# A change to a kernel

A Trainium2 kernel in raw Bass. Each change is traced through the code before it is run; then its result is given, and at the end why.

## The inputs

From the reference program:

~~~python
kernel_name = 'mk_vit_tower_d2_tok_img256_r4_e4b103'
~~~

The reference program's inputs, by name, type and shape:

~~~text
x: float32 [4, 3, 224, 224]
L0_tok_ln1_g: float32 [192]
L0_tok_ln1_b: float32 [192]
L0_tok_W1: float32 [192, 64]
L0_tok_b1: float32 [64]
L0_tok_ln2_g: float32 [64]
L0_tok_ln2_b: float32 [64]
L0_tok_Wp1: float32 [64, 64]
L0_tok_bp1: float32 [64]
L0_tok_lnp_g: float32 [64]
L0_tok_lnp_b: float32 [64]
L0_tok_Wp2: float32 [64, 64]
L0_tok_bp2: float32 [64]
L0_attn_wq: float32 [64, 64]
L0_attn_wk: float32 [64, 64]
L0_attn_wv: float32 [64, 64]
L0_attn_wa: float32 [64, 128]
L0_attn_wg: float32 [64, 64]
L0_attn_wo: float32 [64, 64]
L0_attn_gn_weight: float32 [64]
L0_attn_gn_bias: float32 [64]
L0_attn_bias: float32 [64]
L0_ffn_sW1: float32 [64, 64]
L0_ffn_sb1: float32 [64]
L0_ffn_sW2: float32 [64, 128]
L0_ffn_sb2: float32 [128]
L0_ffn_sW3: float32 [128, 64]
L0_ffn_sb3: float32 [64]
L0_ffn_eW1: float32 [4, 64, 128]
L0_ffn_eb1: float32 [4, 128]
L0_ffn_eW2: float32 [4, 128, 64]
L0_ffn_eb2: float32 [4, 64]
L0_ffn_eW3: float32 [4, 64, 64]
L0_ffn_eb3: float32 [4, 64]
L0_ffn_gW: float32 [64, 4]
L0_ffn_gb: float32 [4]
L1_attn_Q: float32 [8, 32, 64]
L1_attn_K: float32 [8, 32, 64]
L1_attn_VO: float32 [8, 64, 64]
L1_ffn_router_w: float32 [8, 64]
L1_ffn_w1: float32 [8, 64, 64]
L1_ffn_b1: float32 [8, 64]
L1_ffn_w2: float32 [8, 64, 64]
L1_ffn_b2: float32 [8, 64]
~~~

## The kernel

This version passes the check below. Parts that the changes do not touch are left out, as marked.

~~~python
from contextlib import ExitStack
import numpy as np
import concourse.bass as bass
from concourse import mybir
from concourse.alu_op_type import AluOpType as ALU
F32 = mybir.dt.float32
F32R = mybir.dt.float32r
ACT = mybir.ActivationFunctionType
AX = mybir.AxisListType
B, C, IMG, PS = 4, 3, 224, 8
NP = IMG // PS
TOK = NP * NP
HALF = TOK // 2
HCOL = NP // 2
D = 64
FEAT = C * PS * PS
KF = FEAT // 2
REP = 3
EPS = 1e-5
T = 112
NT = TOK // T
REST = HALF % T
OROWS = D + REST
HEADS, R = 8, 32
HG = 4
NH = B * HEADS
LEAD = 14
HEAD_HALVES = 2 * NT
RING = 3
E0, E1 = 4, 8
PAIRS = E1 // 2
GT = 98
NGT = HALF // GT
# ... lines 34 to 39 stand in the diff
        self.n, self.reg = start, 0
    def one(self):
        self.n += 1
        return 1
# ... lines 44 to 48 left out
    before = {t: t.n for t in per}
# ... lines 50 to 57 left out
TABLE_A = [("ident", 128), ("w1_t", FEAT), ("c64", D), ("ln1_g", 2), ("ln1_b", 2), ("b1", 1),
# ... lines 59 to 77 left out
def build(nc, x, table_a, table_b, out):
    ctx = ExitStack()
    with ctx:
        def sem(name):
            return ctx.enter_context(nc.semaphore(name))
        def sb(stack, name, shape, dt=F32):
            return stack.enter_context(nc.sbuf_tensor(name, shape, dt))
        wb = sb(ctx, "wb", [128, WIDTH_B])
        H = sb(ctx, "H", [128, B, HALF])
        xhat = sb(ctx, "xhat", [128, B, HALF])
        eps = sb(ctx, "eps", [128, 1])
# ... lines 89 to 95 stand in the diff
        mT = sb(ctx, "mT", [2 * NT, T], F32R)
        reg1 = ExitStack()
        state = sb(reg1, "state", [128, B, HALF])
        act = sb(reg1, "act", [128, B, HALF])
# ... lines 100 to 129 left out
        QKH = sb(reg1, "QKH", [128, 2, B * 2, TOK], F32R)
        QKL = sb(reg1, "QKL", [128, 2, B * 2, TOK], F32R)
        reg2 = ExitStack()
        wa = sb(reg2, "wa", [128, WIDTH_A])
        XF = sb(reg2, "XF", [D, B, TOK])
        sq = sb(reg2, "sq", [128, B, HALF])
# ... lines 136 to 151 stand in the diff
        sqm = sb(reg1, "sqm", [128, B, HALF])
        rsm = sb(reg1, "rsm", [128, HALF])
        wT1 = sb(reg1, "wT1", [96, B, HALF], F32R)
        mb2r = sb(reg1, "mb2r", [96, 2, 128], F32R)
# ... lines 156 to 162 left out
        P = ctx.enter_context(nc.psum_tensor("P", [128, 8, 512], F32))
        def bank(n, w=HALF):
            return P[:, n, 0:w]
        def A(name, rows=128):
            lo, hi = COLS_A[name]
            return wa[0:rows, lo:hi]
        def Bt(name, rows=128):
            lo, hi = COLS_B[name]
            return wb[0:rows, lo:hi]
        def col(name, n=0, rows=128):
# ... lines 173 to 179 left out
        pixels_in, wa_in, wb_in = sem("pixels_in"), sem("wa_in"), sem("wb_in")
        xf_in = [sem(f"xf_in{b}") for b in range(B)]
        vec_step, act_step = sem("vec_step"), sem("act_step")
        pair_full, pair_done, turned_full, turned_done = sem("pair_full"), sem("pair_done"), sem("turned_full"), sem("turned_done")
        gate_full, gate_used, base_ready = sem("gate_full"), sem("gate_used"), sem("base_ready")
        out_full, out_done = sem("out_full"), sem("out_done")
        w1_full, w1_ready, wp1_full, wp1_ready = sem("w1_full"), sem("w1_ready"), sem("wp1_full"), sem("wp1_ready")
        eps_set, woy_ready, sel0_ready, sel1_ready = sem("eps_set"), sem("woy_ready"), sem("sel0_ready"), sem("sel1_ready")
        stats_ready, sd_ready, xn_ready = sem("stats_ready"), sem("sd_ready"), sem("xn_ready")
        turned, xT_ready, patch_full, t0_done = sem("turned"), sem("xT_ready"), sem("patch_full"), sem("t0_done")
        vo_full, vb_ready = sem("vo_full"), sem("vb_ready")
        bias_in, bias_full, rows0_cleared = sem("bias_in"), sem("bias_full"), sem("rows0_cleared")
        means_set, copied, rstd_full = sem("means_set"), sem("copied"), sem("rstd_full")
        centred, squared, var_full, rstd_ready, normed = (sem("centred"), sem("squared"), sem("var_full"),
                                                          sem("rstd_ready"), sem("normed"))
        main_full, silu_ready, h0_ready = sem("main_full"), sem("silu_ready"), sem("h0_ready")
        h_ready = sem("h_ready")
        rows_cleared, logits_read = sem("rows_cleared"), sem("logits_read")
        logits_out, logits_turned = sem("logits_out"), sem("logits_turned")
        logits_full, expo_in, expo_out, gates_ready = (sem("logits_full"), sem("expo_in"), sem("expo_out"),
                                                       sem("gates_ready"))
        hid_full, hid_done = sem("hid_full"), sem("hid_done")
        wbc_full, wbc_done, moe_full = sem("wbc_full"), sem("wbc_done"), sem("moe_full")
        qk_full, qk_hi, qk_lo = sem("qk_full"), sem("qk_hi"), sem("qk_lo")
        qk_raw, pool_hi, qk_split = sem("qk_raw"), sem("pool_hi"), sem("qk_split")
# ... lines 205 to 210 stand in the diff
        st_full, exp_done, av_done, ctx_done = sem("st_full"), sem("exp_done"), sem("av_done"), sem("ctx_done")
        proj_full, proj_done = sem("proj_full"), sem("proj_done")
        added, summed, join_full = sem("added"), sem("summed"), sem("join_full")
        stored = [sem(f"stored{b}") for b in range(B)]
        block = ctx.enter_context(nc.Block())
# ... lines 216 to 218 left out
        XV_BANK = 7
# ... lines 220 to 225 left out
        MAX_BANKS, SCORE_BANK, OUT_BANK = (0, 1, 2, 6), 3, 7
        CTX_AT = 2
        CTX_BANK = SCORE_BANK + CTX_AT
        MAX_ROWS, FIRST_ROWS = (MAX_BANKS[3], 0), (XV_BANK, 0)
        OUT_AT = (3, 5)
        EARLY, LAST = range(B - 1), B - 1
# ... lines 232 to 276 left out
        def score_bank(j):
            return SCORE_BANK + j % RING
# ... lines 279 to 304 left out
        rows = out.rearrange("b (k i h j cd) d -> b i k h j (cd d)", k=REP, i=NP, h=2, j=OJ)
        BY_ACT = {(1, 1): range(REP), (2, 1): range(1), (B - 1, 1): range(REP)}
        def store(queue, b, j, copies):
            queue.wait_ge(out_done, 2 * b + 2)
            for k in copies:
                queue.dma_start(rows[b, :, k, :, j, :], OT[j * NP:(j + 1) * NP, b, :, :]).then_inc(stored[b], 16)
        @block.sync
        def _(sync):
# ... lines 313 to 316 left out
            sync.dma_start(wa[:, EARLY_A:WIDTH_A], table_a[:, EARLY_A:WIDTH_A]).then_inc(wb_in, 16)
            sync.dma_start(wb[:, :], table_b).then_inc(wb_in, 16)
            def features_in(b):
                sync.wait_ge(normed, 4 * ATT + b + 1)
                for h in range(2):
                    sync.dma_start(XF[:, b, h * HALF:(h + 1) * HALF],
                                   xhat[h * D:(h + 1) * D, b, :]).then_inc(xf_in[b], 16)
            def fill_stacks(i, s, queries=0, keys=0):
                rows = slice(s * R, (s + 1) * R)
                if queries:
                    sync.wait_ge(qk_lo, queries)
                for dst, src in ((Qs[0:R, s, :], QKH[rows, 0, i, :]), (Qs[R:2 * R, s, :], QKH[rows, 0, i, :]),
                                 (Qs[2 * R:3 * R, s, :], QKL[rows, 0, i, :])):
                    sync.dma_start(dst.bitcast(F32), src.bitcast(F32)).then_inc(slot_in[s], 16)
                if keys:
                    sync.wait_ge(qk_lo, keys)
                for dst, src in ((Ks[0:R, s, :], QKH[rows, 1, i, :]), (Ks[R:2 * R, s, :], QKL[rows, 1, i, :]),
                                 (Ks[2 * R:3 * R, s, :], QKH[rows, 1, i, :])):
                    sync.dma_start(dst.bitcast(F32), src.bitcast(F32)).then_inc(slot_in[s], 16)
# ... lines 336 to 341 stand in the diff
                    sync.dma_start(Qs[96 + r:97 + r, s, :].bitcast(F32), mT[r * NT:(r + 1) * NT, :].bitcast(F32)).then_inc(mrow_in[s], 16)
            features_in(0)
            fill_stacks(0, 0, queries=2, keys=4)
            fill_stacks(0, 1)
# ... lines 346 to 349 left out
            sync.wait_ge(xv_done, 1)
            sync.wait_ge(vb_ready, 1)
            fill_values(0, 0, 0)
            rows_to_stack(0, 0)
# ... lines 354 to 359 stand in the diff
                    fill_stacks(i + 1, s)
# ... lines 361 to 366 stand in the diff
                heads(2 * b + 1, b + 1, 0)
            sync.wait_ge(qk_split, 4)
            repeat(sync, 0, B - 1, {}, image)
            heads(2 * B - 2, B - 1, 1)
# ... lines 371 to 380 left out
        def _(scalar):
# ... lines 382 to 417 left out
            def rstd(dst, variance, small):
                nc.scalar.activation(dst, variance, ACT.Ln, bias=small).then_inc(act_step, steps.one())
                scalar.wait_ge(act_step, steps.now())
                nc.scalar.activation(dst, dst, ACT.Exp, scale=-0.5).then_inc(rstd_ready, 1)
            def norm(S):
                if S != TOK2:
                    nc.scalar.preload_act_table_set(LN_EXP)
                for b in range(B):
# ... lines 426 to 428 left out
                    rows = state[:, b, :] if S == TOK2 else xhat[:, b, :] if S == MOE0 else rows_bank(S, b)
# ... lines 430 to 460 left out
            for b in range(B + 1):
# ... lines 462 to 482 left out
                if b == 2:
                    nc.scalar.preload_act_table_set(LN_EXP)
                    scalar.wait_ge(var_full, ATT + 1)
                    rstd(rs[0:R, :], P[0:R, 4, 0:HALF], eps[0:R, :])
            def project_high(n):
                q, g = QK_ORDER[n]
                for h in range(2):
                    scalar.wait_ge(qk_full, 2 * n + h + 1)
                    nc.scalar.activation(QKH[:, q, g, h * HALF:(h + 1) * HALF], bank(FIRST_RING[n % 2][h]), ACT.Copy)\
                      .then_inc(qk_hi, 1)
            def project_raw(b, n):
                q, g = QK_ORDER[n]
                m = RAW.index((b, n))
                for h in range(2):
                    scalar.wait_ge(qk_full, 8 * b + 2 * n + h + 1)
                    nc.scalar.activation(QKL[:, q, 2 * b + g, h * HALF:(h + 1) * HALF].bitcast(F32),
                                         bank(raw_banks(m)[h]), ACT.Copy).then_inc(qk_raw, 1)
# ... lines 500 to 507 stand in the diff
                scalar.wait_ge(centred, 4 * (ATT - GATE) + b + 1)
                nc.scalar.activation(sq[:, b, :], bank(3 + b), ACT.Square).then_inc(squared, 1)
            scalar.wait_ge(var_full, ATT + 2)
            rstd(rs[:, :], bank(7), eps[:, :])
# ... lines 512 to 514 left out
            def max_rows(i, s, place):
                n, at = place
                scalar.wait_ge(turn_full, 4 * i + s + 1)
                nc.scalar.activation(mT[:, :], P[0:2 * NT, n, at:at + T], ACT.Copy).then_inc(turn_done, 1)
            for j in range(LEAD):
                if j == 8:
                    max_rows(0, 0, FIRST_ROWS)
                for kind, *at in BETWEEN.get(j, ()):
                    if kind == "qk":
                        project_raw(*at)
                    else:
# ... lines 526 to 533 stand in the diff
                if not first:
                    scalar.wait_ge(proj_full, n)
                nc.scalar.activation(CT[:, :], bank(CTX_BANK), ACT.Copy).then_inc(ctx_done, 1)
            def half_distance(k):
                n = slice(0, NROWS) if k == 0 else slice(NROWS, None)
                scalar.wait_ge(expo_in, 4 + k)
                nc.scalar.activation(gate1.e21[:, n], gate1.d21[:, n], ACT.Tanh, scale=-0.5).then_inc(expo_out, 1)
            def four_heads(i, first=False, final=False):
                for s in range(4):
# ... lines 543 to 546 left out
                    for u in range(NT):
# ... lines 548 to 563 left out
            def gelu(m):
                scalar.wait_ge(pair_full, m + 1)
                n = hidden_pair(m)
                nc.scalar.activation(g1[:, m // PAIRS, m % PAIRS, :, :], P[:, n:n + 2, 0:HALF], ACT.Gelu,
                                     bias=Bt("mb1")[:, m % PAIRS:m % PAIRS + 1]).then_inc(pair_done, 1)
# ... lines 569 to 576 left out
            def rows_out_of(b, part):
                c0, c1 = OUT_PARTS[part]
                scalar.wait_ge(out_full, 2 * b + part + 1)
                nc.scalar.activation(OT[:, b, :, :].rearrange("p h (c d) -> p h c d", d=D)[:, :, c0:c1, :],
                                     P[0:OJ * NP, block_bank(b, part), 0:(c1 - c0) * 128].rearrange("p (c h d) -> p h c d", h=2, d=D),
                                     ACT.Copy).then_inc(out_done, 1)
# ... lines 583 to 591 left out
        def _(pool):
            pool.wait_ge(t0_done, GROUPS)
            nc.gpsimd.memset(gate0.wsp[:, :, :].bitcast(F32), 0.0).then_inc(rows0_cleared, 1)
            for m, (b, n) in enumerate(RAW):
                for q, g in (QK_ORDER[n],):
                    for h in range(2):
                        k = 2 * m + h
                        cols = (slice(None), q, 2 * b + g, slice(h * HALF, (h + 1) * HALF))
                        pool.wait_ge(qk_raw, k + 1)
                        nc.gpsimd.tensor_copy(QKH[cols], QKL[cols].bitcast(F32)).then_inc(pool_hi, 1)
                        pool.wait_ge(pool_hi, k + 1)
                        nc.gpsimd.tensor_tensor(QKL[cols], QKL[cols].bitcast(F32), QKH[cols].bitcast(F32), ALU.subtract)\
                          .then_inc(qk_split, 1)
            def add_head(b, h):
                pool.wait_ge(proj_done, HEADS * b + h + 1)
                if h == 0:
                    nc.gpsimd.tensor_copy(OUT[:, b, :], part[:, 0, :]).then_inc(added, 1)
# ... lines 609 to 619 stand in the diff
            for b in EARLY:
                base(b)
            add_head(B - 1, HEADS - 2)
            base(LAST)
        @block.tensor
        def _(pe):
            def mm(dst, lhsT, rhs, start=True, stop=True, **more):
                return nc.tensor.matmul(dst, lhsT, rhs, start=start, stop=stop, **more)
# ... lines 628 to 634 left out
            def turn(g, p):
                pe.wait_ge(xn_ready, g + 1)
                for q in range(4):
                    for k in range(2):
                        last = mm(P[0:KF, 2 * p + k, q * T:(q + 1) * T], xn[:, p, q, k * KF:(k + 1) * KF], A("ident", T)[:, 0:T])
# ... lines 640 to 661 left out
            def norm(S, source=None, count=None, meanwhile=None):
                if source is not None:
                    for b in range(B):
                        pe.wait_ge(source, count(b))
                        mm(bank(b), Bt("center"), H[:, b, :]).then_inc(centred, 1)
# ... lines 667 to 674 left out
                for b in range(B):
                    if S != TOK2:
                        pe.wait_ge(copied, B * (S - POOL3) + b + 1)
                    rows = slice(b * R, (b + 1) * R)
                    mm(rstd_bank(S, b), spread[rows, :], rstd_buf(S)[rows, :]).then_inc(rstd_full, 1)
            pe.wait_ge(wb_in, 32)
            def centred_weights():
# ... lines 682 to 686 left out
                mm(P[:, 2, 128:256], A("wo_t"), Bt("center")).then_inc(wp1_full, 1)
# ... lines 688 to 701 left out
            for b in range(B):
                pe.wait_ge(normed, 4 * TOK2 + b + 1)
                mm(bank(b), wp1g[:, :], xhat[:, b, :]).then_inc(main_full, 1)
# ... lines 705 to 737 left out
                    last = nc.tensor.transpose(P[0:GT, 4, ct * 128:(ct + 1) * 128], gate.lt[:, ct * GT:(ct + 1) * GT], Bt("ident"))
# ... lines 739 to 756 left out
            def shared_first(b):
                mm(bank(bank_of(("s1", b), 0)), A("sw1"), xhat[:, b, :]).then_inc(hid_full, 1)
            def first_layer(b, amid=None):
                for e in range(E0):
                    if e == ROWS_AT and amid is not None:
                        amid()
                    for h in range(2):
                        n, rows = bank_of(("l1", b, e, h), 0), slice(h * D, (h + 1) * D)
                        mm(bank(n), ew1[rows, e, :], xhat[rows, b, :]).then_inc(hid_full, 1)
# ... lines 766 to 776 left out
            def broadcast_gate(sel, rows, n):
                if n >= 2:
                    pe.wait_ge(wbc_done, n - 1)
                mm(bank(WBC_BANKS[n % 2]), sel, rows).then_inc(wbc_full, 1)
            qk = A("qk").rearrange("p (q g h n) -> p q g h n", q=2, g=2, h=2)
            def project_pair(b, n):
                q, g = QK_ORDER[n]
                for h in range(2):
# ... lines 785 to 795 left out
                    rows = slice(h * D, (h + 1) * D)
                    mm(bank(banks[h]), qk[rows, q, g, h, :], xhat[rows, b, :]).then_inc(qk_full, 1)
            def centre(b):
# ... lines 799 to 801 left out
                mm(bank(max(4, 3 + b)), Bt("center"), H[:, b, :]).then_inc(centred, 1)
# ... lines 803 to 809 left out
            def spread_rstd(images, ready):
                pe.wait_ge(rstd_ready, ready)
                for b in images:
                    pe.wait_ge(copied, B * (ATT - POOL3) + b + 1)
                    rows = slice(b * R, (b + 1) * R)
                    mm(bank(max(4, 3 + b)), spread[rows, :], rs[rows, :]).then_inc(rstd_full, 1)
# ... lines 816 to 824 left out
            for b in range(B):
                second_layer(b, 1)
                pe.wait_ge(hid_done, HID["s1", b] + 1)
                for h in range(2):
                    rows = slice(h * D, (h + 1) * D)
                    mm(bank(bank_of(("s2", b, h), 0)), sw2[rows, h, :], s1[rows, :]).then_inc(hid_full, 1)
# ... lines 831 to 846 left out
                for part in range(2):
                    mm(bank(7), eb3r[:, part, :], wT0[:, :], part == 0, False, skip_group_check=True)
                for h in range(2):
                    mm(P[h * D:(h + 1) * D, 7, 0:HALF], A("sw3"), s2[:, h, :], False, False, skip_group_check=True)
# ... lines 851 to 855 left out
                for m in range(E0):
# ... lines 857 to 860 left out
                    last = mm(P[h * D:(h + 1) * D, 7, 0:HALF], ew3[:, m // 2, :], h2[:, m // 2, h, :], False,
                              m // 2 == E0 // 2 - 1, skip_group_check=True)
                last.then_inc(moe_full, 1)
            centre(2)
            centre(3)
            variances(range(B), 7)
            for n in range(2, 4):
                project_pair(0, n)
            spread_rstd(range(1, B), ATT + 2)
            def turn_values(b):
                pe.wait_ge(xf_in[b], 32)
# ... lines 872 to 886 stand in the diff
                    pe.wait_ge(slot_in[s], 96 * (i + 1))
                if back is not None:
                    pe.wait_ge(max_done, half - back + 1)
                mm(P[0:T, bank_, 0:HALF], Qs[0:96, s, t * T:(t + 1) * T], Ks[0:96, s, c * HALF:(c + 1) * HALF]).then_inc(max_full, 1)
            def max_turn(i, s, place):
                n, at = place
                pe.wait_ge(mhl_ready, 4 * i + s + 1)
                nc.tensor.transpose(P[0:2 * NT, n, at:at + T], mhl[:, :].bitcast(F32), Bt("ident", T)[:, 0:T]).then_inc(turn_full, 1)
            def score_half(i, s, u, c, first):
                k = HEAD_HALVES * (4 * i + s) + 2 * u + c
                j = 2 * u + c
                if u == 0 and c == 0:
                    pe.wait_ge(mrow_in[s], 32 * (i + 1))
                if j == CTX_AT and not (first and s == 0):
# ... lines 901 to 919 stand in the diff
                    pe.wait_ge(ctx_done, n + 1)
                    if not first:
                        pe.wait_ge(proj_done, n)
                    for k in range(2):
# ... lines 924 to 931 left out
            def join(b, n):
                if b in EARLY:
                    pe.wait_ge(max_done, HEAD_HALVES * NH)
# ... lines 935 to 937 left out
                for k in range(HALF // T):
                    for h in range(2):
                        mm(P[h * D:(h + 1) * D, n, k * T:(k + 1) * T], OUT[0:T, b, (2 * k + h) * D:(2 * k + h + 1) * D],
                           Bt("ident", T)[:, 0:T])
                for h in range(2):
                    own = slice(h * D, h * D + REST)
                    last = mm(P[h * D:(h + 1) * D, n, HALF - REST:HALF], OUT[own, b, (NT - 1) * D:NT * D], Bt("ident")[own, own])
                last.then_inc(join_full, 1)
            def centre_rows(b, n):
                pe.wait_ge(h_ready, 2 * B + b + 1)
                mm(bank(n), Bt("center"), H[:, b, :]).then_inc(centred, 1)
# ... lines 949 to 955 left out
            def spread_rows(images, n):
                pe.wait_ge(rstd_ready, FIRST_ROUND + (LAST in images))
                for b in images:
                    rows = slice(0, R) if b == LAST else slice(b * R, (b + 1) * R)
                    mm(bank(n + b % B if b != LAST else n), spread[rows, :], rsm[rows, :]).then_inc(rstd_full, 1)
# ... lines 961 to 966 left out
            def turn_router(images, n):
                rows = len(images) * R
# ... lines 969 to 973 left out
            def four_heads(i, first=False, final=False):
                for s in range(4):
                    ahead, more = (i + (s >= 2), (s + 2) % 4), not (final and s >= 2)
                    for u in range(NT):
                        if final and s == 2 and u in (0, 2, 4):
                            join(u // 2, u // 2)
                        if final and s == 3:
                            if u == 0:
                                spread_rows(EARLY, 0)
                            elif u == 2:
                                router(EARLY, 0)
                            elif u == 4:
# ... lines 986 to 995 left out
                                max_half(*ahead, u, c, max_bank(j), last_max(j))
                            score_half(i, s, u, c, first)
                    if final and s == 2:
                        for b in EARLY:
# ... lines 1000 to 1009 stand in the diff
                if j == 8:
                    pe.wait_ge(xv_done, 2)
                    max_turn(0, 0, FIRST_ROWS)
                for c in range(2):
                    max_half(0, j // 7, j % 7, c, (2 * j + c + 1) % RING, RING if j > 1 or (j, c) == (1, 1) else None)
# ... lines 1015 to 1019 left out
            pe.wait_ge(xv_done, B)
# ... lines 1021 to 1024 left out
            mw1 = Bt("mw1").rearrange("p (e n) -> p e n", e=PAIRS)
            mw2 = Bt("mw2").rearrange("p (e n) -> p e n", e=PAIRS)
            def hidden_layer(m):
                if m == 0:
                    pe.wait_ge(logits_read, 1)
                if m == 1:
                    pe.wait_ge(exp_done, HEAD_HALVES * NH)
# ... lines 1032 to 1035 left out
                for h in range(2):
                    rows = slice(h * D, (h + 1) * D)
# ... lines 1038 to 1076 left out
            pe.wait_ge(ctx_done, NH)
# ... lines 1078 to 1125 left out
        def _(vector):
            steps = Tally()
            def own():
# ... lines 1129 to 1133 left out
            nc.vector.memset(Ks[96:98, :, :].bitcast(F32), 1.0).then_inc(ones_set, 1)
# ... lines 1135 to 1175 left out
            def norm(S, between=None):
                for b in squared_by_vector(S):
                    wait_centred(vector, S, b)
                    nc.vector.tensor_tensor(square_buf(S)[:, b, :], state[:, b, :], state[:, b, :], ALU.mult).then_inc(squared, 1)
# ... lines 1180 to 1194 left out
                for b in range(B):
# ... lines 1196 to 1198 left out
                    nc.vector.tensor_tensor((act if S == GATE else xhat)[:, b, :], (state if S == TOK2 else xhat)[:, b, :],
                                            rstd_bank(S, b), ALU.mult).then_inc(normed, 1)
            def weights():
# ... lines 1202 to 1208 left out
                nc.vector.tensor_scalar(ycol[:, :], col("gn_w"), 0.0, col("gn_b"), ALU.mult, ALU.add).then_inc(vec_step, steps.one())
                own()
                nc.vector.tensor_tensor(biasc[:, 0:1], biasc[:, 0:1], P[:, 0, 0:1], ALU.add).then_inc(wp1_ready, 1)
                nc.vector.tensor_scalar(woy[:, :], A("wo"), ycol[:, :], None, ALU.mult)
                nc.vector.tensor_scalar(woyc[:, :], P[:, 2, 128:256], ycol[:, :], None, ALU.mult).then_inc(woy_ready, 1)
            def later_operands():
                vector.wait_ge(vo_full, 1)
                for h in range(2):
                    part_ = slice(h * D, (h + 1) * D)
                    at = h * (D + 1)
                    nc.vector.tensor_copy(VB[part_, :, at:at + D], P[part_, 5, 0:HEADS * D].rearrange("p (e d) -> p e d", d=D))
                    last = nc.vector.tensor_copy(VB[part_, :, at + D], wa[part_, COLS_A["e63"][0]:COLS_A["e63"][1]].broadcast_to([D, HEADS]))
# ... lines 1221 to 1223 left out
                split_weights(eb3r[:, 0, :], eb3r[:, 1, :], A("eb3", 96)).then_inc(sel0_ready, 1)
            vector.wait_ge(wb_in, 32)
            own()
            nc.vector.tensor_copy(means[:, 0:2], Bt("mean")[:, 0:128:D]).then_inc(vec_step, steps.one())
# ... lines 1228 to 1233 stand in the diff
            def tokenizer_out():
                for b in range(B):
                    vector.wait_ge(main_full, B + b + 1)
                    nc.vector.tensor_scalar(H[:, b, :], main_bank(GATE, b), col("bp2"), None, ALU.add).then_inc(h0_ready, 1)
            def gate_out():
                vector.wait_ge(h0_ready, B)
                for b in range(B):
                    vector.wait_ge(main_full, 3 * B + b + 1)
                    nc.vector.scalar_tensor_tensor(H[:, b, :], main_bank(MOE0, b), col("abias"), H[:, b, :], ALU.add, ALU.add)\
# ... lines 1243 to 1245 left out
            def tt(o, a, b_, op):
                nc.vector.tensor_tensor(o, a, b_, op).then_inc(vec_step, steps.one())
                own()
            def reduce(o, a, op):
                nc.vector.tensor_reduce(o, a, AX.X, op).then_inc(vec_step, steps.one())
                own()
# ... lines 1252 to 1254 left out
            def gating():
                N, E = B * NGT * 2, E0
# ... lines 1257 to 1263 left out
                nc.vector.tensor_tensor(gate.dif, gate.a[:, :, :], over(gate.m), ALU.subtract).then_inc(expo_in, 1)
                vector.wait_ge(expo_in, 1)
                nc.vector.scalar_tensor_tensor(gate.s1[:, :, :], gate.dif, 0.0, idx, ALU.is_equal, ALU.mult)                  .then_inc(vec_step, steps.one())
# ... lines 1267 to 1269 left out
                nc.vector.scalar_tensor_tensor(gate.p[:, :, :], gate.s1[:, :, :], -1e30, gate.dif, ALU.mult, ALU.add)                  .then_inc(vec_step, steps.one())
                own()
                nc.vector.tensor_reduce(gate.d21, gate.p[:, :, :], AX.X, ALU.max).then_inc(expo_in, 1)
# ... lines 1273 to 1279 left out
                nc.vector.scalar_tensor_tensor(gate.d21, gate.e21, -1.0, gate.v1[:, :], ALU.add, ALU.mult).then_inc(expo_in, 1)
# ... lines 1281 to 1284 left out
                nc.vector.tensor_scalar(gate.v1[:, :], gate.e21, 0.5, 0.5, ALU.mult, ALU.add).then_inc(vec_step, steps.one())
                nc.vector.tensor_scalar(gate.v2[:, :], gate.e21, -0.5, 0.5, ALU.mult, ALU.add).then_inc(vec_step, steps.one())
# ... lines 1287 to 1295 left out
                nc.vector.tensor_tensor(lo, w, hi.bitcast(F32), ALU.subtract).then_inc(gates_ready, 1)
            copy_logits(gate0, 1)
            gating()
            def times_gate(n, buf):
                vector.wait_ge(wbc_full, n + 1)
                nc.vector.tensor_tensor(buf, bank(WBC_BANKS[n % 2]), buf, ALU.mult).then_inc(wbc_done, 1)
            for b in range(B):
# ... lines 1303 to 1307 left out
                if b == 0:
                    vector.wait_ge(centred, 4 * (ATT - GATE) + 1)
                    nc.vector.tensor_copy(xhat[:, 0, :], bank(4)).then_inc(copied, 1)
                    vector.wait_ge(copied, B * (ATT - POOL3) + 1)
                    nc.vector.tensor_tensor(sq[:, 0, :], xhat[:, 0, :], xhat[:, 0, :], ALU.mult).then_inc(squared, 1)
                elif b == 1:
                    vector.wait_ge(rstd_full, B * ATT + 1)
                    nc.vector.tensor_tensor(xhat[:, 0, :], xhat[:, 0, :], bank(4), ALU.mult).then_inc(normed, 1)
# ... lines 1316 to 1321 left out
            for b in range(1, B):
                vector.wait_ge(squared, B * ATT + b + 1)
                nc.vector.tensor_copy(xhat[:, b, :], bank(3 + b)).then_inc(copied, 1)
            for b in range(1, B):
                vector.wait_ge(rstd_full, B * ATT + b + 1)
                nc.vector.tensor_tensor(xhat[:, b, :], xhat[:, b, :], bank(3 + b), ALU.mult).then_inc(normed, 1)
            def row_max(i, s, t, c, n):
                vector.wait_ge(max_full, HEAD_HALVES * (4 * i + s) + 2 * t + c + 1)
                nc.vector.tensor_reduce(mx[:, s % 2, c, t:t + 1], bank(n)[0:T, :], AX.X, ALU.max)\
                  .then_inc(max_done, 1)
            def minus_max(i, s, turns):
# ... lines 1333 to 1337 left out
                nc.vector.tensor_scalar(mhl[:, 0:NT], mxf[:, :], -1.0, None, ALU.mult).then_inc(vec_step, steps.one())
                own()
                nc.vector.scalar_tensor_tensor(mhl[:, NT:2 * NT], mxf[:, :], -1.0, mhl[:, 0:NT].bitcast(F32),
                                               ALU.mult, ALU.subtract).then_inc(mhl_ready, 1)
            def divide(i, s, first=False):
# ... lines 1343 to 1350 left out
                nc.vector.tensor_tensor(part[:, s % 3, :].rearrange("p (t d) -> p t d", d=D), got[:, :, 0:D],
                                        zi[:, :].unsqueeze(2).broadcast_to([OROWS, NT, D]), ALU.mult).then_inc(proj_done, 1)
# ... lines 1353 to 1373 left out
            def operands():
                nc.vector.tensor_copy(sel1r[:, :, :, :], Bt("sel1", 96).rearrange("p (e h n) -> p e h n", e=PAIRS, h=2))\
                  .then_inc(sel1_ready, 1)
                split_weights(mb2r[:, 0, :], mb2r[:, 1, :], Bt("mb2", 96)).then_inc(sel1_ready, 1)
            def join_rows(b, n):
                vector.wait_ge(join_full, b + 1)
                nc.vector.tensor_tensor(H[:, b, :], bank(n), H[:, b, :], ALU.add).then_inc(h_ready, 1)
            def centred_rows(b, n):
# ... lines 1382 to 1385 left out
                nc.vector.tensor_copy(xhat[:, b, :], bank(n)).then_inc(copied, 1)
                if b == LAST:
                    vector.wait_ge(copied, B * (MOE1 - POOL3) + b + 1)
                    nc.vector.tensor_tensor(sqm[:, b, :], xhat[:, b, :], xhat[:, b, :], ALU.mult).then_inc(squared, 1)
            def normalised(b, n):
                vector.wait_ge(copied, B * (MOE1 - POOL3) + b + 1)
                vector.wait_ge(rstd_full, B * MOE1 + b + 1)
                nc.vector.tensor_tensor(xhat[:, b, :], xhat[:, b, :], bank(n), ALU.mult).then_inc(normed, 1)
            def copy_router(images, n):
                rows = len(images) * R
# ... lines 1396 to 1406 left out
            def route(images, bank_, stage):
                k, E = int(LAST in images), E1
                n = slice(NROWS, None) if k else slice(0, NROWS)
                N = len(images) * NGT * 2
# ... lines 1411 to 1487 left out
class Gate:
    def __init__(self, tile, E):
        N = B * NGT * 2
# ... lines 1491 to 1498 left out
def kernel(**inputs):
# ... lines 1500 to 1539 left out
    def gate_biases(v):
        E = v.shape[0]
# ... lines 1542 to 1583 left out
~~~

## The check

Each version is built for the chip and then run in the instruction-level simulator with its race detector on. The run must end, and the outputs must be finite and agree with the reference within bounds. A version can fail by a data race, a semaphore race, a deadlock, NaN or inf, wrong values, a read of memory that it has not written, or a refusal by the build. The simulator fills memory that was never written with NaN and refuses most reads of bytes that still belong to an earlier tile. The race detector takes semaphore waits and drains, with what follows from them, as order. Queue order serves between TensorE's matmuls and transposes, except in the row-tile case below; on another engine it does not order a compute instruction's write after an earlier compute instruction's read, whatever the distance. It also counts as data races, when nothing orders them, two engines on one PSUM bank and 32-partition quadrant, reads included; two matmuls from different row tiles of one tiling mode into one bank and quadrant; and two Pool instructions in which different Q7 cores both read or both write the same 16 partitions, the cores being counted from each operand's start partition. A wait on an engine's compute instruction covers its earlier compute instructions. Most reads of SBUF or PSUM bytes last written under another tensor's name are refused, padding included.

## Change 1, to the kernel above

~~~diff
--- before.py
+++ after.py
@@ -34,6 +34,10 @@
 NQ = 2 * NGT
 HROWS = 98
 OJ, OC = 2, HCOL // 2
+KT = 128
+NK = TOK // KT
+LEFT = TOK - NK * KT
+COPIES = KT // LEFT
 GROUPS = 7
 class Tally:
     def __init__(self, start=0):
@@ -89,7 +93,8 @@
         means = sb(ctx, "means", [128, R])
         spread = sb(ctx, "spread", [128, 128])
         VB = sb(ctx, "VB", [128, HEADS, 2 * D + 2])
-        XV = sb(ctx, "XV", [T, B, NT, D])
+        XV = sb(ctx, "XV", [KT, B, NK, D])
+        masks = sb(ctx, "masks", [KT, 4])
         mx = sb(ctx, "mx", [T, 2, 2, NT])
         mxf = sb(ctx, "mxf", [T, NT])
         mhl = sb(ctx, "mhl", [T, 2 * NT], F32R)
@@ -136,16 +141,22 @@
         rs = sb(reg2, "rs", [128, HALF])
         reg2.close()
         reg2 = ExitStack()
-        XVs = sb(reg2, "XVs", [T, 4, NT * D])
+        XVs = sb(reg2, "XVs", [KT, 4, NK * D])
         VBs = sb(reg2, "VBs", [128, 4, 2 * D + 2])
-        PT = sb(reg2, "PT", [T, NT, TOK])
+        PT = sb(reg2, "PT", [KT, NK, TOK])
+        E = sb(reg2, "E", [KT, HALF])
+        Z = sb(reg2, "Z", [KT, HALF], F32R)
+        VLs = sb(reg2, "VLs", [KT, 4, 2 * D], F32R)
         CT = sb(reg2, "CT", [128, HALF])
         zi = sb(reg2, "zi", [OROWS, NT])
         part = sb(reg2, "part", [OROWS, 3, NT * D])
         OUT = sb(reg2, "OUT", [OROWS, B, NT * D])
-        sb(reg2, "past_norm", [128, 160])
         Qs = sb(reg2, "Qs", [HROWS, 4, TOK], F32R)
         Ks = sb(reg2, "Ks", [HROWS, 4, TOK], F32R)
+        left = sb(reg2, "left", [KT, B, D])
+        left_hi = sb(reg2, "left_hi", [KT, B, D], F32R)
+        left_lo = sb(reg2, "left_lo", [KT, B, D])
+        VL = sb(reg2, "VL", [KT, B, 2 * D], F32R)
         reg2.close()
         reg1.close()
         reg1 = ExitStack()
@@ -205,6 +216,9 @@
         xv_full, xv_done, ones_set = sem("xv_full"), sem("xv_done"), sem("ones_set")
         slot_in = [sem(f"slot_in{s}") for s in range(4)]
         value_in = [sem(f"value_in{s}") for s in range(4)]
+        left_in = [sem(f"left_in{s}") for s in range(4)]
+        masks_set, left_step, left_ready = sem("masks_set"), sem("left_step"), sem("left_ready")
+        z_hi, z_ready = sem("z_hi"), sem("z_ready")
         mrow_in = [sem(f"mrow_in{s}") for s in range(4)]
         max_full, max_done, mhl_ready = sem("max_full"), sem("max_done"), sem("mhl_ready")
         turn_full, turn_done = sem("turn_full"), sem("turn_done")
@@ -336,6 +350,8 @@
             def fill_values(b, group, s):
                 sync.dma_start(XVs[:, s, :], XV[:, b, :, :].rearrange("p t d -> p (t d)")).then_inc(value_in[s], 16)
                 sync.dma_start(VBs[:, s, :], VB[:, group * 4 + s, :]).then_inc(value_in[s], 16)
+            def fill_left(b, s):
+                sync.dma_start(VLs[:, s, :].bitcast(F32), VL[:, b, :].bitcast(F32)).then_inc(left_in[s], 16)
             def rows_to_stack(i, s):
                 sync.wait_ge(turn_done, 4 * i + s + 1)
                 for r in range(2):
@@ -354,6 +370,9 @@
             for s in range(1, 4):
                 fill_values(0, 0, s)
             rows_to_stack(0, 1)
+            sync.wait_ge(left_ready, 2)
+            for s in range(4):
+                fill_left(0, s)
             def heads(i, b, group):
                 for s in range(4):
                     sync.wait_ge(st_full, HEAD_HALVES * (4 * i + s + 1))
@@ -361,6 +380,7 @@
                     rows_to_stack(i + (s >= 2), (s + 2) % 4)
                     sync.wait_ge(proj_full, 4 * i + s + 1)
                     fill_values(b, group, s)
+                    fill_left(b, s)
             def image(b):
                 heads(2 * b, b, 1)
                 sync.wait_ge(qk_split, 2 * len(RAW))
@@ -500,8 +520,9 @@
             def values_out(b):
                 scalar.wait_ge(xv_full, b + 1)
                 nc.scalar.activation(XV[:, b, :, 0:D - 1],
-                                     P[0:T, XV_BANK, 0:NT * D].rearrange("p (t d) -> p t d", d=D)[:, :, 0:D - 1],
-                                     ACT.Copy).then_inc(xv_done, 1)
+                                     P[0:KT, XV_BANK, 0:NK * D].rearrange("p (t d) -> p t d", d=D)[:, :, 0:D - 1],
+                                     ACT.Copy)
+                nc.scalar.activation(left[:, b, 0:D - 1], P[0:KT, XV_BANK, NK * D:NK * D + D - 1], ACT.Copy).then_inc(xv_done, 1)
             for n in range(2):
                 project_high(n)
             for b in range(1, B):
@@ -526,8 +547,15 @@
                         values_out(*at)
             def exp_half(n, s, u, c):
                 scalar.wait_ge(st_full, HEAD_HALVES * n + 2 * u + c + 1)
-                nc.scalar.activation(PT[:, u, c * HALF:(c + 1) * HALF],
-                                     P[0:T, score_bank(2 * u + c), 0:HALF],
+                if u == 0:
+                    own = slice(c * D, (c + 1) * D)
+                    dst = E[own, :]
+                    if c == 0 and not (isinstance(n, int) and n == 0):
+                        scalar.wait_ge(z_ready, 2 * n)
+                else:
+                    own = slice(0, KT)
+                    dst = PT[:, u - 1, c * HALF:(c + 1) * HALF]
+                nc.scalar.activation(dst, P[own, score_bank(2 * u + c), 0:HALF],
                                      ACT.Exp, scale=float(D) ** -0.5).then_inc(exp_done, 1)
             def context_out(n, first):
                 scalar.wait_ge(av_done, 7 * n + 7)
@@ -609,11 +637,41 @@
                 else:
                     pool.wait_ge(added, HEADS * b + h)
                     nc.gpsimd.tensor_tensor(OUT[:, b, :], OUT[:, b, :], part[:, h % HG % 3, :], ALU.add).then_inc(added, 1)
+            def left_operands():
+                pool.wait_ge(xv_done, B)
+                pool.wait_ge(masks_set, 1)
+                nc.gpsimd.memset(left[:, :, D - 1:D], 1.0).then_inc(left_step, 1)
+                pool.wait_ge(left_step, 1)
+                nc.gpsimd.tensor_copy(left_hi[:, :, :], left[:, :, :]).then_inc(left_step, 1)
+                pool.wait_ge(left_step, 2)
+                nc.gpsimd.tensor_tensor(left_lo[:, :, :], left[:, :, :], left_hi[:, :, :].bitcast(F32), ALU.subtract).then_inc(left_step, 1)
+                pool.wait_ge(left_step, 3)
+                nc.gpsimd.tensor_scalar(left[:, :, :], left_hi[:, :, :].bitcast(F32), masks[:, 0:1], None, ALU.mult).then_inc(left_step, 1)
+                nc.gpsimd.tensor_scalar(left_lo[:, :, :], left_lo[:, :, :], masks[:, 1:2], None, ALU.mult).then_inc(left_step, 1)
+                pool.wait_ge(left_step, 5)
+                nc.gpsimd.tensor_tensor(left[:, :, :], left[:, :, :], left_lo[:, :, :], ALU.add).then_inc(left_step, 1)
+                pool.wait_ge(left_step, 6)
+                for h in range(2):
+                    nc.gpsimd.tensor_scalar(VL[:, :, h * D:(h + 1) * D], left[:, :, :], masks[:, 2 + h:3 + h], None, ALU.mult)\
+                      .then_inc(left_ready, 1)
+            def split_left(n):
+                pool.wait_ge(exp_done, HEAD_HALVES * n + 2)
+                if n:
+                    pool.wait_ge(av_done, 7 * n)
+                nc.gpsimd.tensor_copy(Z[:, :], E[:, :]).then_inc(z_hi, 1)
+                pool.wait_ge(z_hi, n + 1)
+                for own in (slice(32, 64), slice(96, 128)):
+                    nc.gpsimd.tensor_tensor(Z[own, :], E[own, :], Z[own, :].bitcast(F32), ALU.subtract).then_inc(z_ready, 1)
+            left_operands()
+            split_left(0)
             for n in range(NH - 3):
+                split_left(n + 1)
                 add_head(n // HEADS, n % HEADS)
+            split_left(NH - 2)
             pool.wait_ge(join_full, 1)
             nc.gpsimd.memset(gate1.wsp[:, :, :].bitcast(F32), 0.0).then_inc(rows_cleared, 1)
             add_head(B - 1, HEADS - 3)
+            split_left(NH - 1)
             def base(b):
                 pool.wait_ge(normed, 4 * MOE1 + b + 1)
                 nc.gpsimd.tensor_tensor(HX[:, b, :], H[:, b, :], xhat[:, b, :], ALU.add).then_inc(base_ready, 1)
@@ -872,15 +930,16 @@
                 if b == 0:
                     pe.wait_ge(ones_set, 1)
                     mm(P[0:OROWS, OUT_BANK, 0:NT * (D + 1)], Bt("mean", T)[:, 0:OROWS],
-                       XV[:, 2:4, :, :].rearrange("p b t d -> p (b t d)")[:, 0:NT * (D + 1)])
+                       XV[0:T, 2:4, :, :].rearrange("p b t d -> p (b t d)")[:, 0:NT * (D + 1)])
                 else:
                     pe.wait_ge(xv_done, b)
                 if b >= 2:
                     pe.wait_ge(turn_done, 1)
-                for t in range(NT):
-                    last = nc.tensor.transpose(P[0:T, XV_BANK, t * D:(t + 1) * D], XF[:, b, t * T:(t + 1) * T],
-                                               Bt("ident", D)[:, 0:D])
-                last.then_inc(xv_full, 1)
+                for t in range(NK):
+                    nc.tensor.transpose(P[0:KT, XV_BANK, t * D:(t + 1) * D], XF[:, b, t * KT:(t + 1) * KT],
+                                        Bt("ident", D)[:, 0:D])
+                mm(P[0:KT, XV_BANK, NK * D:(NK + 1) * D],
+                   XF[:, b, NK * KT:TOK].unsqueeze(1).broadcast_to([D, COPIES, LEFT]), Bt("ident", D)[:, 0:D]).then_inc(xv_full, 1)
             def max_half(i, s, t, c, bank_, back):
                 half = HEAD_HALVES * (4 * i + s) + 2 * t + c
                 if t == 0 and c == 0:
@@ -901,19 +960,25 @@
                     pe.wait_ge(ctx_done, 4 * i + s)
                 elif not (first and s == 0 and j < RING):
                     pe.wait_ge(exp_done, k - last_score(j) + 1)
-                mm(P[0:T, score_bank(j), 0:HALF], Ks[:, s, u * T:(u + 1) * T],
-                   Qs[:, s, c * HALF:(c + 1) * HALF]).then_inc(st_full, 1)
+                keys = (Ks[:, s, (u - 1) * KT:u * KT] if u else
+                        Ks[:, s, NK * KT:TOK].unsqueeze(1).broadcast_to([HROWS, COPIES, LEFT]))
+                mm(P[0:KT, score_bank(j), 0:HALF], keys, Qs[:, s, c * HALF:(c + 1) * HALF]).then_inc(st_full, 1)
             def context_tile(i, s, u):
                 n = 4 * i + s
                 if u == 0:
                     pe.wait_ge(value_in[s], 32 * (i + 1))
                     pe.wait_ge(exp_done, HEAD_HALVES * (n + 1) - RING + 1)
-                elif 2 * u + 2 > HEAD_HALVES - RING + 1:
-                    pe.wait_ge(exp_done, HEAD_HALVES * n + 2 * u + 2)
+                elif 2 * u + 4 > HEAD_HALVES - RING + 1:
+                    pe.wait_ge(exp_done, HEAD_HALVES * n + 2 * u + 4)
                 for h in range(2):
                     last = mm(P[h * D:(h + 1) * D, CTX_BANK, 0:HALF], XVs[:, s, u * D:(u + 1) * D], PT[:, u, h * HALF:(h + 1) * HALF],
-                              u == 0, u == NT - 1, skip_group_check=True)
+                              u == 0, False, skip_group_check=True)
                 last.then_inc(av_done, 1)
+            def context_left(i, s):
+                n = 4 * i + s
+                pe.wait_ge(left_in[s], 16 * (i + 1))
+                pe.wait_ge(z_ready, 2 * n + 2)
+                mm(bank(CTX_BANK), VLs[:, s, :], Z[:, :], False, True, skip_group_check=True).then_inc(av_done, 1)
             def head_out(i, s, first, half):
                 n, W = 4 * i + s, D + 1
                 if half == 0:
@@ -1000,10 +1065,11 @@
                             centre_rows(b, b)
                     if not (first and s == 0):
                         head_rest((s - 1) % 4)
-                    for u in range(NT):
+                    for u in range(NK):
                         context_tile(i, s, u)
                         if final and s == 2 and u == 2:
                             row_variances(EARLY, 0)
+                    context_left(i, s)
             turn_values(0)
             pe.wait_ge(qk_raw, 4)
             for j in range(LEAD):
@@ -1228,6 +1294,11 @@
             for h in range(2):
                 last = nc.vector.tensor_copy(spread[h * D:(h + 1) * D, :], Bt("sel1", D)[:, 0:128])
             last.then_inc(means_set, 1)
+            nc.vector.tensor_reduce(masks[:, 0:2], Bt("ident").rearrange("p (g k c) -> p k g c", k=2, c=LEFT), AX.XY, ALU.add)
+            for h in range(2):
+                for half in range(2):
+                    last = nc.vector.memset(masks[half * D:(half + 1) * D, 2 + h:3 + h], float(h == half))
+            last.then_inc(masks_set, 1)
             norm(TOK2, weights)
             norm(POOL3)
             later_operands()
~~~

### Trace

1. The diff, hunk by hunk.
 - Constants: KT=128, NK=784//128=6, LEFT=16, COPIES=8.
 - `XV` becomes [128,4,6,64]; `masks` [128,4] is new.
 - Region 2: `XVs` and `PT` shrink; `E`, `Z`, `VLs` are added; `past_norm` is removed; `left`, `left_hi`, `left_lo`, `VL` follow `Ks`.
 - Semaphores `left_in`, `masks_set`, `left_step`, `left_ready`, `z_hi`, `z_ready` are added.
 - Sync: `fill_left`, four initial fills and one per head.
 - Scalar: `values_out` makes two copies; `exp_half` sends u=0 to `E` and the rest to `PT[u-1]`.
 - Pool: `left_operands` and `split_left` are interleaved with `add_head`.
 - TensorE: six transposes and a broadcast matmul into bank 7; 128-row scores; six context tiles and `context_left`.
 - Vector: fills `masks`.

2. Layout, in bytes from the start of region 2. Before: 7168+2080+21952+1568+32+5376+7168+640 puts `Qs` at 45984. After: 6144+2080+18816+1568+1568+2048+1568+32+5376+7168 puts it at 46368. Does removing `past_norm` pull `Qs` back over the normalisation buffers? No, it lies 384 bytes further on. The new tail starts at 71456 and takes 5120 bytes. `XV` shrinks by 1024 and `masks` adds 16. Net growth is about 4.4 KiB; hidden allocations leave the total unformed.

3. Values. Transposes t=0..5 fill columns 0..383 of bank 7, and the matmul fills 384..447 with 8×16=128 stationary columns. Output rows are the 16 leftover tokens repeated. `xv_done` sits on the second Scalar copy and covers the first; TensorE waits on it before the next image. The priming matmul reads 455 of 768 elements of `XV[0:T, 2:4]`. Its initial write is in omitted Vector lines, so the printed code shows no fault there.

4. Masks. The reduce over g and c gives column 0 = 1 where p%32<16 and column 1 = 1 elsewhere. Columns 2 and 3 select the lower and upper 64 partitions. `left_step` runs 1, 2, 3, then two increments to 5, then 6; each Pool dependency waits on the full count. `left` has its ones column from the memset before it is read. `VL` therefore holds V high in the first 16 rows of each 32 and V low in the next, placed in the columns of its half.

5. Mathematics of `context_left`. Partitions 0-31 of `Z` hold E high and 32-63 hold E low, likewise in the upper half. The four 16-row products are high·high, high·low, low·high and low·low, whose sum is E·V for half 0. The upper 64 partitions do this for half 1. Start flags: the u=0 tiles clear quadrants 0-1 and 2-3 separately, and later matmuls accumulate, matching the Trainium skill's PSUM page. The arithmetic is right.

6. Context waits. Tile u reads `PT[:,u]`, written by score pair u+1, so it needs 14n+2u+4. At u=0 the wait is 14n+12, enough through u=4; at u=5 it is 14n+14. `av_done` remains 6+1=7 per head, so `7*n+7` in `context_out` holds. The next head's `st_full` is issued after this head's context matmuls on TensorE, so the `PT` rewrite is behind the reads.

7. Does `E` or `Z` get overwritten early? For head n>0, the c=0 exponential waits `z_ready` 2n, which is split n-1 complete. `split_left(n)` waits `exp_done` 14n+2 and `av_done` 7n, so the matmul of head n-1 has read `Z`. `context_left` waits 2n+2. First trip: 2; middle n=15: 32; last n=31: 64. These close.

8. Deadlock. Pool does splits 1..29 with adds 0..28, split 30, the wait on `join_full`, add 29, then split 31. TensorE issues `join(0)` at the start of head 30, not behind the Pool's memset. Exp of head 31 needs `z_ready` 62, supplied by split 30 before that Pool wait. Add 29 needs head 29's division, produced during head 30. `left_in[s]` receives 16 initially plus seven refills, reaching 128; each refill is behind `proj_full`. No cycle appears in the printed lines.

9. Pool core assignment. The full-width `tensor_copy(Z[:, :], E[:, :])` has core k on partitions 16k. `tensor_tensor(Z[32:64], ...)` starts at 32, so cores 0 and 1 take 32-47 and 48-63, previously the share of cores 2 and 3. For 96:128, cores 0 and 1 take the usual share of cores 6 and 7. Is the copy ordered before them? Yes, by `pool.wait_ge(z_hi, n + 1)`. The two slices are disjoint in partitions.

10. What follows them on Pool? In the first trip, `split_left(1)` is followed by `add_head(0, 0)`: `pool.wait_ge(proj_done, 1)` and then `tensor_copy(OUT[:, b, :], part[:, 0, :])` over 120 partitions from 0. There core 2 reads and writes partitions 32-47, while the subtraction had core 0 on those partitions. Does `proj_done` 1 imply `z_ready` 4? It comes from head 0's division and needs only head 0's splits, which is `z_ready` 2. Nothing waits for split 1.

11. Middle trip n=12: `split_left(13)` is followed by `add_head(1, 4)`, waiting `proj_done` 13 and `added` 12. Both concern earlier heads, and neither covers `z_ready` 28. The last loop trip n=28 has the same shape. The Trainium skill's GPSIMD page says consecutive Pool instructions are no barrier between cores. The stated check counts different cores both reading or both writing the same 16 partitions, and names partitions rather than bytes; reads alone could not otherwise conflict. Under that wording these pairs are unordered.

12. Is the next split similarly exposed? Its `exp_done` wait is behind an exponential that waited on `z_ready`, so that pair closes. In the loop, the exposure is between the subtractions and `add_head`.

13. Forecast: numerics, counts and deadlock orders close. The remaining finding is the shifted-core Pool subtraction beside an unguarded full-width Pool add, present in every loop trip. The expected first failure is a data race; doubt remains over whether the detector requires shared bytes as well as shared partitions.

Verdict before the run: it fails with a data race (chance of passing: 42 in 100).

### Result

The version was refused by the build.

~~~text
AssertionError: matmul: the stationary operand (lhsT) lowers to [[3136, 64], [0, 8], [1, 16]], which must be a [K, M] pattern with exactly one free dimension (got 3 dims including the partition dim); slice or rearrange lhsT so its free dims merge (the compiler back end: "RHS AP can only have one free dimension")
  line 682, in build: @block.tensor
  line 1073, in _: turn_values(0)
  line 941, in turn_values: mm(P[0:KT, XV_BANK, NK * D:(NK + 1) * D],
  line 685, in mm: return nc.tensor.matmul(dst, lhsT, rhs, start=start, stop=stop, **more)
~~~

## Trying a fix

The matmul refuses its stationary operand because `[[3136, 64], [0, 8], [1, 16]]` has two free dimensions. It is `XF[:, b, NK * KT:TOK]` broadcast in `turn_values`: 64 partitions, 8 copies at step 0, 16 tokens, and step 0 cannot merge with step 1. The change wrote the same slip in `score_half`, where `Ks` is broadcast for `u == 0`. Output rows cannot be placed in groups of 16, so both operands need real repeated columns. DMA sources may repeat: 7 further copies follow `TOK` in `Ks`, giving 128 contiguous columns, and `VL`, idle until `xv_done` reaches `B`, first holds the feature copies. `left_hi` and `left_lo` move into the halves of `VL` to pay for the wider `Ks`. Steps 10 and 11 also found the subtractions of `split_left` unordered before `add_head`; a wait on `z_ready` closes that.

~~~diff
--- before.py
+++ after.py
@@ -153,8 +153,6 @@
         OUT = sb(reg2, "OUT", [OROWS, B, NT * D])
         Qs = sb(reg2, "Qs", [HROWS, 4, TOK], F32R)
-        Ks = sb(reg2, "Ks", [HROWS, 4, TOK], F32R)
+        Ks = sb(reg2, "Ks", [HROWS, 4, (NK + 1) * KT], F32R)
         left = sb(reg2, "left", [KT, B, D])
-        left_hi = sb(reg2, "left_hi", [KT, B, D], F32R)
-        left_lo = sb(reg2, "left_lo", [KT, B, D])
         VL = sb(reg2, "VL", [KT, B, 2 * D], F32R)
         reg2.close()
@@ -336,4 +334,6 @@
                     sync.dma_start(XF[:, b, h * HALF:(h + 1) * HALF],
                                    xhat[h * D:(h + 1) * D, b, :]).then_inc(xf_in[b], 16)
+                sync.dma_start(VL[0:D, b, :].bitcast(F32).rearrange("p (k c) -> p k c", c=LEFT),
+                               xhat[D:2 * D, b, HALF - LEFT:HALF].unsqueeze(1).broadcast_to([D, COPIES, LEFT])).then_inc(xf_in[b], 16)
             def fill_stacks(i, s, queries=0, keys=0):
                 rows = slice(s * R, (s + 1) * R)
@@ -347,5 +347,7 @@
                 for dst, src in ((Ks[0:R, s, :], QKH[rows, 1, i, :]), (Ks[R:2 * R, s, :], QKL[rows, 1, i, :]),
                                  (Ks[2 * R:3 * R, s, :], QKH[rows, 1, i, :])):
-                    sync.dma_start(dst.bitcast(F32), src.bitcast(F32)).then_inc(slot_in[s], 16)
+                    sync.dma_start(dst[:, 0:TOK].bitcast(F32), src.bitcast(F32)).then_inc(slot_in[s], 16)
+                    sync.dma_start(dst[:, TOK:(NK + 1) * KT].bitcast(F32).rearrange("p (k c) -> p k c", c=LEFT),
+                                   src[:, NK * KT:TOK].bitcast(F32).unsqueeze(1).broadcast_to([R, COPIES - 1, LEFT])).then_inc(slot_in[s], 16)
             def fill_values(b, group, s):
                 sync.dma_start(XVs[:, s, :], XV[:, b, :, :].rearrange("p t d -> p (t d)")).then_inc(value_in[s], 16)
@@ -643,12 +645,13 @@
                 nc.gpsimd.memset(left[:, :, D - 1:D], 1.0).then_inc(left_step, 1)
                 pool.wait_ge(left_step, 1)
-                nc.gpsimd.tensor_copy(left_hi[:, :, :], left[:, :, :]).then_inc(left_step, 1)
+                hi, lo = VL[:, :, 0:D], VL[:, :, D:2 * D].bitcast(F32)
+                nc.gpsimd.tensor_copy(hi, left[:, :, :]).then_inc(left_step, 1)
                 pool.wait_ge(left_step, 2)
-                nc.gpsimd.tensor_tensor(left_lo[:, :, :], left[:, :, :], left_hi[:, :, :].bitcast(F32), ALU.subtract).then_inc(left_step, 1)
+                nc.gpsimd.tensor_tensor(lo, left[:, :, :], hi.bitcast(F32), ALU.subtract).then_inc(left_step, 1)
                 pool.wait_ge(left_step, 3)
-                nc.gpsimd.tensor_scalar(left[:, :, :], left_hi[:, :, :].bitcast(F32), masks[:, 0:1], None, ALU.mult).then_inc(left_step, 1)
-                nc.gpsimd.tensor_scalar(left_lo[:, :, :], left_lo[:, :, :], masks[:, 1:2], None, ALU.mult).then_inc(left_step, 1)
+                nc.gpsimd.tensor_scalar(left[:, :, :], hi.bitcast(F32), masks[:, 0:1], None, ALU.mult).then_inc(left_step, 1)
+                nc.gpsimd.tensor_scalar(lo, lo, masks[:, 1:2], None, ALU.mult).then_inc(left_step, 1)
                 pool.wait_ge(left_step, 5)
-                nc.gpsimd.tensor_tensor(left[:, :, :], left[:, :, :], left_lo[:, :, :], ALU.add).then_inc(left_step, 1)
+                nc.gpsimd.tensor_tensor(left[:, :, :], left[:, :, :], lo, ALU.add).then_inc(left_step, 1)
                 pool.wait_ge(left_step, 6)
                 for h in range(2):
@@ -663,4 +666,5 @@
                 for own in (slice(32, 64), slice(96, 128)):
                     nc.gpsimd.tensor_tensor(Z[own, :], E[own, :], Z[own, :].bitcast(F32), ALU.subtract).then_inc(z_ready, 1)
+                pool.wait_ge(z_ready, 2 * n + 2)
             left_operands()
             split_left(0)
@@ -927,5 +931,5 @@
             spread_rstd(range(1, B), ATT + 2)
             def turn_values(b):
-                pe.wait_ge(xf_in[b], 32)
+                pe.wait_ge(xf_in[b], 48)
                 if b == 0:
                     pe.wait_ge(ones_set, 1)
@@ -940,9 +944,9 @@
                                         Bt("ident", D)[:, 0:D])
                 mm(P[0:KT, XV_BANK, NK * D:(NK + 1) * D],
-                   XF[:, b, NK * KT:TOK].unsqueeze(1).broadcast_to([D, COPIES, LEFT]), Bt("ident", D)[:, 0:D]).then_inc(xv_full, 1)
+                   VL[0:D, b, :].bitcast(F32), Bt("ident", D)[:, 0:D]).then_inc(xv_full, 1)
             def max_half(i, s, t, c, bank_, back):
                 half = HEAD_HALVES * (4 * i + s) + 2 * t + c
                 if t == 0 and c == 0:
-                    pe.wait_ge(slot_in[s], 96 * (i + 1))
+                    pe.wait_ge(slot_in[s], 144 * (i + 1))
                 if back is not None:
                     pe.wait_ge(max_done, half - back + 1)
@@ -961,6 +965,6 @@
                 elif not (first and s == 0 and j < RING):
                     pe.wait_ge(exp_done, k - last_score(j) + 1)
-                keys = (Ks[:, s, (u - 1) * KT:u * KT] if u else
-                        Ks[:, s, NK * KT:TOK].unsqueeze(1).broadcast_to([HROWS, COPIES, LEFT]))
+                at = (u - 1) % (NK + 1) * KT
+                keys = Ks[:, s, at:at + KT]
                 mm(P[0:KT, score_bank(j), 0:HALF], keys, Qs[:, s, c * HALF:(c + 1) * HALF]).then_inc(st_full, 1)
             def context_tile(i, s, u):
~~~

Both stationary operands become 128 contiguous columns. The memset of `Ks[96:98, :, :]` covers the wider rows. Each key fill makes nine DMAs, hence 144, and each feature image three, hence 48. `Ks` gains 1792 bytes and the two removed tensors give back 2048. The risks are a left-out wait on either count, a refusal of a broadcast DMA source, and an overlap of the new region with buffers still live: `E` lies in the third image of `XF`, whose exact start is not printed. Chance of passing: 60 in 100.

The patched version passed the check.

The run confirms that the patched version builds and passes the check; it was not run on a chip. The patch cures the refused operands for the check. No run tested the `z_ready` wait alone, so its need is not proven. The nine DMAs that the try counts belong to a whole stack fill: three for the queries and six for the keys. The price is three more DMAs per stack fill and one more per image. `max_half` now waits at 144 for copies that it does not read; a semaphore of their own, awaited in `score_half` at `u == 0`, would spare that.

## Why change 1 failed

The deciding rule comes from the message: lhsT must have exactly one free dimension. Two free dimensions merge only if the outer step equals the inner count times the inner step, here 16 × 1, and a broadcast's step is 0. Before the change both operands were unit-step slices, `XF[:, b, t * T:(t + 1) * T]` and `Ks[:, s, u * T:(u + 1) * T]`, and 784 tokens divide into seven groups of 112, so no leftover had to be repeated.

On a chip. The build refuses this version, so no program exists and nothing reaches a chip.

The trace in hindsight. Step 3 went wrong. It counted the operand as "8×16=128 stationary columns" and took the product for a legal shape, without writing out the pattern. The printed `.unsqueeze(1).broadcast_to([D, COPIES, LEFT])` stands in the lhsT position of `mm(dst, lhsT, rhs, ...)`. No step examined the same form in `keys`; step 5 declared the arithmetic right and step 13 closed the numerics without any operand check.

The Pool race of steps 9 to 12 never came to a run: the split's subtractions on `slice(32, 64)` and `slice(96, 128)` stand beside `add_head`, which covers 120 partitions from 0, as step 10 says, and not the full width of step 13. It is a separate matter from the refusal. The patched version orders the pair, because `split_left` now ends with `pool.wait_ge(z_ready, 2 * n + 2)`. That a version without this wait would be reported for it is likely; not run.

To carry over. When a change feeds a broadcast or rearranged view to a matmul as lhsT, write its [step, count] list and check that the free dimensions merge into one; a correct column total of 128 does not show that.
